# A change to a kernel

A Trainium2 kernel in raw Bass. Each change is traced through the code before it is run; then its result is given, and at the end why.

## The inputs

From the reference program:

~~~python
kernel_name = 'mk_adj_resnorm_d2_adj_r2_f76ee5'
~~~

The reference program's inputs, by name, type and shape:

~~~text
x: float32 [16, 512, 128]
adj: float32 [16, 512, 512]
nodemask: float32 [16, 512]
L0_gnn_weight: float32 [5, 128, 128]
L0_gnn_w_ih: float32 [384, 128]
L0_gnn_w_hh: float32 [384, 128]
L0_gnn_b_ih: float32 [384]
L0_gnn_b_hh: float32 [384]
L1_gnn_W1: float32 [5, 128, 256]
L1_gnn_b1: float32 [5, 256]
L1_gnn_W2: float32 [5, 256, 128]
L1_gnn_b2: float32 [5, 128]
L1_gnn_fusion_w: float32 [5]
~~~

## The kernel

This version passes the check below. Parts that the changes do not touch are left out, as marked.

~~~python
from contextlib import ExitStack
import concourse.bass as bass
from concourse import mybir
ALU = mybir.AluOpType
ACT = mybir.ActivationFunctionType
AX_X = mybir.AxisListType.X
F32 = mybir.dt.float32
F16 = mybir.dt.float16
U32 = mybir.dt.uint32
P = 128
B, N, D = 16, 512, 128
L = 5
NI = N // P
K = B * L
LAST = K - B
GROUPS = [list(range(25)), [0, 1, 2, 3, 4, 5, 6, 7, 8], [0, 9, 10, 11, 12, 13, 14],
          [6, 7, 8, 12, 13, 14], [3, 4, 5, 9, 10, 11]]
G = len(GROUPS)
HID = 256
NH = HID // P
Q = 4
S = P // Q
NC = B // Q
EPS = 1e-5
WARM_UP = 7
WSCALE = 1024.0
UNSCALE = 1.0 / WSCALE
MIDDLE = (14, 62)
SEGMENTS = [0, (1, 13), 13, MIDDLE, 62, 63, 64, 65, 66, 67, 68, 69, 70, (71, 79), 79]
assert (B, L) == (16, 5)
PARTS = [(0, 2), (2, 3), (3, 4)]
JOBS = G * len(PARTS)
PE_END = [("conv", 1), ("step", 80), ("conv", 2), ("step", 81)] + [("conv", t) for t in range(3, JOBS + 3)]
ACT_END = [("conv", 1), ("step", 80), ("conv", 2), ("conv", 3), ("conv", 4), ("conv", 5), ("block", 0), ("conv", 6),
# ... lines 35 to 37 left out
DVE_END = [("step", 80), ("step", 81), ("conv", 3), ("step", 82), ("conv", 4), ("step", 83)] + [
# ... lines 39 to 41 left out
    ("conv", t) for t in range(15, JOBS + 4)] + [("stats", 2), ("out", 2)]
def walk(eng, iteration, before=None):
    for seg in SEGMENTS:
        if isinstance(seg, int):
            if before and seg in before:
                before[seg]()
            iteration(seg, seg)
        else:
            with eng.Fori(seg[0], seg[1] - 3, 4) as k0:
                for j in range(4):
                    iteration(k0 + j, seg[0] + j)
def finish(order, iteration, **parts):
    for what, n in order:
        if what == "step":
            iteration(n, n)
        else:
            parts[what](n)
def job_of(j):
    return (j % G, *PARTS[j // G])
def members_of(g, flat):
    rows = S if max(GROUPS[g]) >= S // 2 else S // 2
    return flat.rearrange("p (x n) -> p x n", n=S)[:, :, 0:rows]
def graph_of(k):
    return k % B if isinstance(k, int) else (k & (B - 1))
def layer_of(k):
    return k // B if isinstance(k, int) else (k >> 4)
def half(k):
    return k // 2 if isinstance(k, int) else (k >> 1)
def quarter(k):
    return k // 4 if isinstance(k, int) else (k >> 2)
def runs_of(members):
    runs = []
    for m in members:
        if runs and runs[-1][-1] == m - 1:
            runs[-1].append(m)
        else:
            runs.append([m])
    return runs
def one(i):
    return slice(i, i + 1) if isinstance(i, int) else bass.ds(i, 1)
def graph_net_kernel(nc, x, adj, nodemask, weight, w_ih, w_hh, b_ih, b_hh, W1, b1, W2, b2, fusion_w, out):
    ctx = ExitStack()
    with ctx:
        def sb(name, shape, dt):
            return ctx.enter_context(nc.sbuf_tensor(name, shape, dt))
        def pb(name, shape):
            return ctx.enter_context(nc.psum_tensor(name, shape, F32))
        def sem(name):
            return ctx.enter_context(nc.semaphore(name))
        A16 = sb("A16", [P, B, NI, N], F16)
        HT = sb("HT", [P, B, 2, N], F16)
        H = sb("H", [P, B, N], F32)
        AS = sb("AS", [P, 2, NI, N], F32)
        XS = sb("XS", [P, 4, NI, D], F32)
        NAT = sb("NAT", [P, 2, 2, NI, D], F16)
        AG = sb("AG", [P, 2, 2, N], F16)
        HF = sb("HF", [P, 2, N], F32)
        Y = sb("Y", [P, 4, NI, D], F32)
        R = sb("R", [P, N], F32)
        Z = sb("Z", [P, N], F32)
        T = sb("T", [P, N], F32)
        NN = sb("NN", [P, N], F32)
        E = sb("E", [P, N], F32)
        WC = sb("WC", [P, L, 2, 3, D], F16)
        WH = sb("WH", [P, 2, 3, D], F16)
        BRZ = sb("BRZ", [P, 2], F32)
        BHN = sb("BHN", [P, 1], F32)
        IDF = sb("IDF", [P, P], F32)
        I32 = sb("I32", [P, S], F32)
        rows_m, rows_i, rows_h, rows_1 = 0, B * NI, B * NI + 3, B * NI + 6
        ROWS = sb("ROWS", [rows_1 + G * NH, P], F32)
        COLS = sb("COLS", [P, rows_1 + G * NH], F32)
        MASK = COLS[:, 0:rows_i].rearrange("p (b i) -> p b i", b=B)
        BI = COLS[:, rows_i:rows_h]
        BH = COLS[:, rows_h:rows_1]
        B1 = COLS[:, rows_1:].rearrange("p (g j) -> p g j", g=G)
        ST = sb("ST", [P, NI, 6], F32)
        MV = sb("MV", [P, 4 + len(PARTS), NI, 2], F32)
        VE = sb("VE", [P, 4 + len(PARTS), NI + 1], F32)
        RS = sb("RS", [P, 4 + len(PARTS), NI + 1], F32)
        NB = sb("NB", [P, 4, NI], F32)
        NHALF = sb("NHALF", [P, G * NC], F32)
        BD = sb("BD", [P, G, NC, Q, S], F32)
        X1 = sb("X1", [P, NC, D], F32)
        CM = sb("CM", [P, G, S], F32)
        CMT = sb("CMT", [P, G, S], F32)
        FW = sb("FW", [P, G], F32)
        FS = sb("FS", [P, 4], F32)
        MS = sb("MS", [P, G], F32)
        DEG = sb("DEG", [P, 3, G * NC], F32)
        DG = [DEG[:, i, :] for i in range(3)]
        scr = A16[:, B - 4:B, :, :].rearrange("p b i n -> p (b i n)").bitcast(F32)
        off = [0]
        def scratch(n):
            off[0] += n
            assert off[0] <= 4 * NI * N // 2
            return scr[:, off[0] - n:off[0]]
        WL = scratch(L * D).rearrange("p (l e) -> p l e", l=L)
        WLT = scratch(L * D).rearrange("p (l e) -> p l e", l=L)
        WI = scratch(3 * D).rearrange("p (g e) -> p g e", g=3)
        WHS = scratch(3 * D).rearrange("p (g e) -> p g e", g=3)
        WIT = scratch(3 * D)
        y_flat = Y[:, :, :, :].rearrange("p s i d -> p (s i d)")
        y_end = G * NC * S
        AM = y_flat[:, 0:y_end].rearrange("p (g c m) -> p g c m", g=G, c=NC)
        AT = y_flat[:, y_end:2 * y_end].rearrange("p (g c m) -> p g c m", g=G, c=NC)
        AB = y_flat[:, 2 * y_end:2 * y_end + NC * S].rearrange("p (c m) -> p c m", c=NC)
        AMF = y_flat[:, 0:y_end].rearrange("p (x m) -> p x m", m=S)
# ... lines 150 to 154 left out
        YM = as_flat[:, w_end:w_end + NI * D].rearrange("p (i d) -> p i d", i=NI)
        lateA = A16[:, :, :, :].rearrange("p b i n -> p (b i n)").bitcast(F32)
        YT = lateA[:, 0:G * N].rearrange("p (g n) -> p g n", g=G)
        H1 = lateA[:, G * N:3 * G * N].rearrange("p (g j n) -> p g j n", g=G, j=NH)
        S2 = lateA[:, 3 * G * N:4 * G * N].rearrange("p (g c e) -> p g c e", g=G, c=NC)
        U = lateA[:, 4 * G * N:(4 * G + 2) * N].rearrange("p (s c e) -> p s c e", s=2, c=NC)
        FU = lateA[:, (4 * G + 2) * N:(4 * G + 3) * N].rearrange("p (c e) -> p c e", c=NC)
        ZO = lateA[:, (4 * G + 3) * N:(4 * G + 4) * N].rearrange("p (c e) -> p c e", c=NC)
# ... lines 163 to 165 left out
        pIN = pb("pIN", [P, N])
# ... lines 167 to 169 left out
        MERGE = (pF, pAG, pR, pHN, pZ)
# ... lines 171 to 174 left out
        ld_r = sem("ld_r")
        ld_c = sem("ld_c")
        ld_f = sem("ld_f")
        ld_g = sem("ld_g")
# ... lines 179 to 189 left out
        chain = sem("chain")
        deg_v = sem("deg_v")
        BD_STEPS = 4 + Q
        bd_p = sem("bd_p")
        am_p = sem("am_p")
        nat_hi = sem("nat_hi")
        nat_lo = sem("nat_lo")
        a_cast = sem("a_cast")
        turn = [sem(f"turn{i}") for i in range(2)]
        hm = sem("hm")
        ag_mm = sem("ag_mm")
        ag_hi = sem("ag_hi")
        ag_lo = sem("ag_lo")
        r_mm = sem("r_mm")
        in_mm = sem("in_mm")
        z_mm = sem("z_mm")
        sig_r = sem("sig_r")
        sig_z = sem("sig_z")
        t_v = sem("t_v")
        u_v = sem("u_v")
        n_a = sem("n_a")
        d_v = sem("d_v")
        e_v = sem("e_v")
        h_v = sem("h_v")
        h_hi = sem("h_hi")
        h_lo = sem("h_lo")
        f_mm = sem("f_mm")
        f_ym = sem("f_ym")
        f_y = sem("f_y")
        f_st = sem("f_st")
        f_mv = sem("f_mv")
        f_var = sem("f_var")
        f_rs = sem("f_rs")
        f_nb = sem("f_nb")
# ... lines 224 to 239 left out
        def _(sp):
            def load_x(slot, b):
                sp.dma_start(XS[:, slot, :, :],
                             x[one(b), :, :].rearrange("b (i p) d -> p (b i) d", p=P)).then_inc(ld_x[slot], 16)
            def load_a(slot, b):
                sp.dma_start(AS[:, slot, :, :],
                             adj[one(b), :, :].rearrange("b (i p) n -> p (b i) n", p=P)).then_inc(ld_a[slot], 16)
            sp.dma_start(WI, w_ih.rearrange("(g c) d -> c g d", c=P)).then_inc(ld_w, 16)
            sp.dma_start(WHS, w_hh.rearrange("(g c) d -> c g d", c=P)).then_inc(ld_w, 16)
# ... lines 249 to 258 left out
            def transpose_x(b, s):
                sp.wait_ge(nat_lo, b + 1)
                sp.dma_start_transpose(HT[:, one(b), :, :].rearrange("p b h (i n) -> p (b h i) n", i=NI),
                                       NAT[:, s % 2, :, :, :].rearrange("p h i d -> p (h i d)"))\
                    .then_inc(turn[s % 2], 16)
            def transpose_h(k, s, b):
                sp.wait_ge(ag_mm, k - 1)
                sp.dma_start_transpose(NAT[:, s % 2, :, :, :].rearrange("p h i d -> p (h i) d"),
                                       HT[:, one(b), :, :].rearrange("p b h n -> p (b h n)"))\
                    .then_inc(turn[s % 2], 16)
            def next_a(k, s):
                sp.wait_ge(a_cast, k - 1)
                load_a(s % 2, k)
            def next_x(k, s):
                sp.wait_ge(nat_lo, k - 3)
                load_x(s % 4, k)
            def late_loads():
                for b in range(4):
                    sp.wait_ge(nat_lo, B - 3 + b)
                    load_x(b, b)
                for q in range(Q):
                    sp.dma_start(AB[S * q:S * q + S, :, :],
                                 adj.rearrange("(c q) n m -> q n c m", q=Q)[q, 0:S, :, 0:S]).then_inc(ld_c, 16)
                sp.wait_ge(a_cast, B)
                sp.dma_start(W1S, W1.rearrange("g d e -> d g e")).then_inc(ld_g, 16)
                sp.dma_start(W2S, W2.rearrange("g (j h) e -> h g j e", j=NH)).then_inc(ld_g, 16)
                sp.dma_start(B2S, b2.partition_broadcast(P)).then_inc(ld_g, 16)
            def store_y(b, slot):
                if isinstance(b, int) and b >= B - 2:
                    sp.wait_ge(f_dn, b - (B - 3))
                else:
                    sp.wait_ge(f_on, b + 1)
                sp.dma_start(out[one(b), S:P, :].rearrange("b p d -> p (b d)"),
                             Y[S:P, slot, 0, :]).then_inc(st_y[slot], 16)
                sp.dma_start(out[one(b), P:N, :].rearrange("b (i p) d -> p (b i) d", p=P),
                             Y[:, slot, 1:NI, :]).then_inc(st_y[slot], 16)
            def next_x_again(f, slot):
                sp.wait_ge(f_y, f + 1)
                load_x(slot, f + 4)
# ... lines 298 to 340 left out
            for slot in range(4):
                sp.wait_ge(st_y[slot], 32 * (B // 4))
            sp.wait_ge(st_z, 16 * NC)
        @block.gpsimd
        def _(pool):
            nc.gpsimd.memset(IDF[:, :], 0.0).then_inc(ident, 1)
            pool.wait_ge(ident, 1)
            nc.gpsimd.affine_select(out=IDF[:, :], in_=IDF[:, :], compare_op=ALU.not_equal, fill=1.0,
                                    base=0, pattern=[[-1, P]], channel_multiplier=1).then_inc(ident, 1)
            nc.gpsimd.memset(NHALF[:, :], -0.5)
            nc.gpsimd.memset(CM[:, :, :], 0.0).then_inc(masks0, 1)
            pool.wait_ge(masks0, 1)
            for g, members in enumerate(GROUPS):
                for run in runs_of(members):
                    last = nc.gpsimd.memset(CM[:, g, run[0]:run[-1] + 1], 1.0)
            last.then_inc(masks0, 1)
            def natural_lo(k, s):
                pool.wait_ge(nat_hi, k + 1)
                nc.gpsimd.tensor_tensor(NAT[:, s % 2, 1, :, :], XS[:, s % 4, :, :], NAT[:, s % 2, 0, :, :],
                                        ALU.subtract).then_inc(nat_lo, 1)
            def iteration(k, s):
                if LAST <= s - 1 < K - 1:
                    pool.wait_ge(n_a, k)
                    pool.wait_ge(h_v, k - 1)
                    nc.gpsimd.tensor_tensor(E[:, :], H[:, one(graph_of(k - 1)), :], NN[:, :],
                                            ALU.subtract).then_inc(d_v, 1)
                if s + 3 < B:
                    natural_lo(k + 3, s + 3)
                if s + 2 < B:
                    b = graph_of(k + 2)
                    pool.wait_ge(turn[s % 2], 16 * (half(k + 2) + 1))
                    nc.gpsimd.tensor_tensor(H[:, one(b), :], HT[:, one(b), 0, :], HT[:, one(b), 1, :],
                                            ALU.add).then_inc(hm, 1)
                if LAST <= s - 3 < K - 1:
                    f, slot = k - 3 - LAST, (s - 3) % 4
                    pool.wait_ge(f_ym, f + 1)
                    if s - 3 >= LAST + 4:
                        pool.wait_ge(st_y[slot], 32 * quarter(f))
                    pool.wait_ge(ld_x[slot], 16 * (B // 4) + 16 * (quarter(f) + 1))
                    nc.gpsimd.tensor_tensor(Y[:, slot, :, :], YM[:, :, :], XS[:, slot, :, :],
                                            ALU.add).then_inc(f_y, 1)
                if LAST <= s - 4 < K:
                    f, w = k - 4 - LAST, (s - 4) % 4
                    pool.wait_ge(f_var, f + 1)
                    nc.gpsimd.tensor_tensor(RS[:, w, :], VE[:, w, :], NHALF[:, 0:NI + 1], ALU.pow).then_inc(f_rs, 1)
            natural_lo(0, 0)
            natural_lo(1, 1)
            natural_lo(2, 2)
            for b in range(2):
                pool.wait_ge(turn[b], 16)
                nc.gpsimd.tensor_tensor(H[:, b, :], HT[:, b, 0, :], HT[:, b, 1, :], ALU.add).then_inc(hm, 1)
            def prepare_adjacency():
                g_ = nc.gpsimd
                n = [0]
                def link(ins):
                    n[0] += 1
                    ins.then_inc(bd_p, 1)
                    pool.wait_ge(bd_p, n[0])
                pool.wait_ge(ld_c, 16 * Q)
                for g in range(G):
                    last = g_.tensor_tensor(AM[:, g, :, :], AB[:, :, :],
                                            CM[:, g:g + 1, :].to_broadcast([P, NC, S]), ALU.mult)
                link(last)
                link(g_.tensor_tensor(AMF, AMF, I32[:, None, :].to_broadcast([P, G * NC, S]), ALU.add))
                g_.memset(BD[:, :, :, :, :].rearrange("p g c q s -> p (g c q s)"), 0.0).then_inc(am_p, 1)
                pool.wait_ge(deg_v, 1)
                link(g_.tensor_tensor(DG[1], DG[0], NHALF[:, :], ALU.pow))
                link(g_.tensor_tensor(DG[2], DG[2], DG[1], ALU.mult))
                g_.tensor_tensor(AMF, AMF, DG[2][:, :, None].to_broadcast([P, G * NC, S]), ALU.mult).then_inc(am_p, 1)
                pool.wait_ge(deg_v, 2)
                pool.wait_ge(am_p, 2)
                for q in range(Q):
                    rows = slice(S * q, S * q + S)
                    link(g_.tensor_tensor(BD[rows, :, :, q, :].rearrange("p g c s -> p (g c) s"),
                                            AT[rows, :, :, :].rearrange("p g c m -> p (g c) m"),
                                            DG[2][rows, :, None].to_broadcast([S, G * NC, S]), ALU.mult))
                assert n[0] == BD_STEPS
            walk(pool, iteration, {62: prepare_adjacency})
            for k in range(K, K + 4):
                iteration(k, k)
            for part, (c0, c1) in enumerate(PARTS):
                pool.wait_ge(z_v, 3 * part + 3)
                nc.gpsimd.tensor_tensor(RS[:, 4 + part, c0:c1], VE[:, 4 + part, c0:c1], NHALF[:, c0:c1],
                                        ALU.pow).then_inc(z_p, 1)
        @block.tensor
        def _(pe):
            mm = nc.tensor.matmul
            pe.wait_ge(ident, 2)
            for _ in range(WARM_UP):
                mm(pAG[:, 0:P], IDF[:, :], IDF[:, :], start=True, stop=True)
            pe.wait_ge(ld_w, 16 * 2)
            for g in range(3):
                nc.tensor.transpose(pR[:, g * D:(g + 1) * D], WI[:, g, :], IDF[:, :])
            last = None
            for g in range(3):
                last = nc.tensor.transpose(pZ[:, g * D:(g + 1) * D], WHS[:, g, :], IDF[:, :])
            last.then_inc(prep_t, 1)
            pe.wait_ge(ld_l, 16)
            for l in range(4):
                nc.tensor.transpose(pIN[:, l * D:(l + 1) * D], WL[:, l, :], IDF[:, :])
            nc.tensor.transpose(pHN[:, 0:D], WL[:, 4, :], IDF[:, :]).then_inc(prep_t, 1)
            def aggregate(k, s):
                b = graph_of(k)
                if s < B - 1:
                    pe.wait_ge(nat_lo, k + 1)
                    pe.wait_ge(a_cast, k + 1)
                else:
                    if s == B - 1:
                        pe.wait_ge(nat_lo, B)
# ... lines 450 to 453 left out
                for h in range(2):
                    for i in range(NI):
                        last = mm(pA2[:, s % 2, :], NAT[:, s % 2, h, i, :], A16[:, one(b), i, :],
                                  start=(h == 0 and i == 0), stop=(h == 1 and i == NI - 1))
                last.then_inc(ag_mm, 1)
            def split_product(bank, w_hi, w_lo, v_hi, v_lo, start, stop):
                mm(bank[:, :], w_hi, v_hi, start=start, stop=False)
                mm(bank[:, :], w_hi, v_lo, start=False, stop=False)
                return mm(bank[:, :], w_lo, v_hi, start=False, stop=stop)
            def gates(k, s, between):
                b = graph_of(k)
                l = layer_of(k) if MIDDLE[0] <= s < MIDDLE[1] else s // B
                ht = [HT[:, one(b), h, :] for h in range(2)]
                pe.wait_ge(turn[s % 2], 16 * (half(k) + 1))
                if s == 0:
# ... lines 469 to 475 left out
                if s > 0:
                    pe.wait_ge(sig_z, k)
                split_product(pZ, WH[:, 0, 1, :], WH[:, 1, 1, :], ht[0], ht[1], True, False)
                between()
                ag = [AG[:, s % 2, h, :] for h in range(2)]
                def wc(h, g):
                    if isinstance(l, int):
                        return WC[:, l, h, g, :]
                    return WC[:, one(l), h, g, :].rearrange("p l d -> p (l d)")
                pe.wait_ge(ag_lo, k + 1)
                split_product(pR, wc(0, 0), wc(1, 0), ag[0], ag[1], False, True).then_inc(r_mm, 1)
                if s > 0:
                    pe.wait_ge(u_v, k)
                split_product(pIN, wc(0, 2), wc(1, 2), ag[0], ag[1], True, True).then_inc(in_mm, 1)
                split_product(pZ, wc(0, 1), wc(1, 1), ag[0], ag[1], False, True).then_inc(z_mm, 1)
            def back(k, s):
                pe.wait_ge(h_v, k + 1)
                if s > LAST:
                    pe.wait_ge(f_ym, k - LAST)
                for i in range(NI):
                    last = nc.tensor.transpose(pF[:, i * P:(i + 1) * P], HF[:, s % 2, i * P:(i + 1) * P], IDF[:, :])
                last.then_inc(f_mm, 1)
            def iteration(k, s):
                if s + 1 < K:
                    aggregate(k + 1, s + 1)
                if s < K:
                    gates(k, s, lambda: back(k - 2, s - 2) if s - 2 >= LAST else None)
                elif s - 2 < K:
                    back(k - 2, s - 2)
            pe.wait_ge(prep_v, 1)
            for l in range(L):
                if l == 3:
                    pe.wait_ge(prep_v, 2)
                mm(MERGE[l][:, 0:3 * D], WLT[:, l, :], WIT, start=True, stop=True).then_inc(prep_t, 1)
            aggregate(0, 0)
            pe.wait_ge(ld_r, 16 * 4)
            rows = ROWS.shape[0]
            nc.tensor.transpose(pIN[:, 0:rows], ROWS[:, :], IDF[0:rows, 0:rows]).then_inc(prep_t, 1)
            banks_s, banks_d = (pHN, pIN), (pA2[:, 0, :], pA2[:, 1, :])
            def conv_a(j):
                g, c0, c1 = job_of(j)
                if j == 0:
                    pe.wait_ge(ld_g, 48)
                    pe.wait_ge(bd_p, BD_STEPS)
                if g == 0:
                    pe.wait_ge(f_nb, Q * c1)
                if j >= 1:
                    pe.wait_ge(c_ae, j)
                for c in range(c0, c1):
                    last = mm(members_of(g, pAG[:, c * P:(c + 1) * P]), X1[:, c, :],
                              members_of(g, BD[:, g, c, :, :].rearrange("p q n -> p (q n)")),
                              start=True, stop=True)
                last.then_inc(c_a, 1)
            def conv_b(j):
                g, c0, c1 = job_of(j)
                pe.wait_ge(c_ae, j + 1)
                for h, bank in enumerate((pR, pZ)):
                    if j == 0:
                        pe.wait_ge((sig_r, sig_z)[h], K)
                    if j >= 1:
                        pe.wait_ge(c_be, NH * (j - 1) + h + 1)
                    mm(members_of(g, bank[:, c0 * P:c1 * P]), W1S[:, g, h * P:(h + 1) * P],
                       members_of(g, YT[:, g, c0 * P:c1 * P]), start=True, stop=True).then_inc(c_b, 1)
            def conv_s(j):
                g, c0, c1 = job_of(j)
                pe.wait_ge(c_be, NH * (j + 1))
                if j == 0:
                    pe.wait_ge(u_v, K)
                if j >= 2:
                    pe.wait_ge(c_se, j - 1)
# ... lines 546 to 551 left out
            def conv_d(j):
                g, c0, c1 = job_of(j)
                pe.wait_ge(c_se, j + 1)
                if j >= 2:
                    pe.wait_ge(c_u, j - 1)
                bank = banks_d[j % 2]
                for c in range(c0, c1):
                    last = mm(bank[:, c * P:(c + 1) * P], BD[:, g, c, :, :].rearrange("p q n -> p (q n)"),
                              S2[:, g, c, :], start=True, stop=True)
                last.then_inc(c_d, 1)
            def conv_turn(t):
                for fn, lag in ((conv_b, 1), (conv_a, 0), (conv_s, 2), (conv_d, 3)):
                    if 0 <= t - lag < JOBS:
                        fn(t - lag)
# ... lines 566 to 568 left out
        def _(act):
            def natural_hi(k, s):
                act.wait_ge(ld_x[s % 4], 16 * (quarter(k) + 1))
                if s >= 2:
                    act.wait_ge(ag_mm, k - 1)
                    act.wait_ge(turn[s % 2], 16 * half(k))
                nc.scalar.activation(NAT[:, s % 2, 0, :, :], XS[:, s % 4, :, :], ACT.Copy).then_inc(nat_hi, 1)
            def aggregated_hi(k, s):
                act.wait_ge(ag_mm, k + 1)
                if s >= 2:
                    act.wait_ge(z_mm, k - 1)
                nc.scalar.activation(AG[:, s % 2, 0, :], pA2[:, s % 2, :], ACT.Copy).then_inc(ag_hi, 1)
            def state_hi(k, s):
                act.wait_ge(h_v, k + 1)
                b = graph_of(k)
                nc.scalar.activation(HT[:, one(b), 0, :], H[:, one(b), :], ACT.Copy).then_inc(h_hi, 1)
            def normalise(k, s, blocks=range(NI)):
                if 0 in blocks:
                    act.wait_ge(f_nb, k - LAST + 1)
                w = s % 4
                for i in blocks:
                    last = nc.scalar.activation(Y[:, w, i, :], Y[:, w, i, :], ACT.Identity,
                                                bias=NB[:, w, i:i + 1], scale=RS[:, w, i:i + 1])
                if NI - 1 in blocks:
                    last.then_inc(f_on, 1)
            def iteration(k, s):
                if s + 1 < K:
                    aggregated_hi(k + 1, s + 1)
                if s + 3 < B:
                    natural_hi(k + 3, s + 3)
                if LAST <= s - 5 < K:
                    normalise(k - 5, s - 5)
                if s < K:
                    act.wait_ge(r_mm, k + 1)
                    if s > 0:
                        act.wait_ge(t_v, k)
                    nc.scalar.activation(R[:, :], pR[:, :], ACT.Sigmoid, bias=BRZ[:, 0:1], scale=UNSCALE)\
                        .then_inc(sig_r, 1)
                if s < K:
                    if 0 <= s - 1 < LAST:
                        state_hi(k - 1, s - 1)
                    act.wait_ge(z_mm, k + 1)
                    if s > 0:
                        act.wait_ge(e_v, k)
                    nc.scalar.activation(Z[:, :], pZ[:, :], ACT.Sigmoid, bias=BRZ[:, 1:2], scale=UNSCALE)\
                        .then_inc(sig_z, 1)
                    act.wait_ge(u_v, k + 1)
                    if s > 0:
                        act.wait_ge(h_v, k)
                    nc.scalar.activation(NN[:, :], T[:, :], ACT.Tanh, bias=BI[:, 2:3], scale=UNSCALE)\
                        .then_inc(n_a, 1)
            act.dma_start(FW[:, :], fusion_w.partition_broadcast(P)).then_inc(ld_f, 16)
            for b in range(2):
                act.dma_start(XS[:, b, :, :], x[b, :, :].rearrange("(i p) d -> p i d", p=P)).then_inc(ld_x[b], 16)
            act.wait_ge(fw_max, 1)
            nc.scalar.activation(FW[:, :], FW[:, :], ACT.Exp, bias=FS[:, 0:1], scale=1.0).then_inc(prep_a, 1)
            natural_hi(0, 0)
            natural_hi(1, 1)
            act.wait_ge(prep_t, 1)
            nc.scalar.activation(WH[:, 0, :, :].rearrange("p g d -> p (g d)"), pZ[:, 0:3 * D], ACT.Copy,
                                 scale=WSCALE).then_inc(w_hi, 1)
            for l in range(L):
                act.wait_ge(prep_t, 3 + l)
                nc.scalar.activation(WC[:, l, 0, :, :].rearrange("p g d -> p (g d)"), MERGE[l][:, 0:3 * D],
                                     ACT.Copy, scale=WSCALE).then_inc(w_hi, 1)
            aggregated_hi(0, 0)
            natural_hi(2, 2)
            act.wait_ge(cols_v, 1)
            def conv_turn(t):
                if 0 <= t - 1 < JOBS:
                    j = t - 1
                    g, c0, c1 = job_of(j)
                    for h, bank in enumerate((pR, pZ)):
                        act.wait_ge(c_b, NH * j + h + 1)
                        nc.scalar.activation(members_of(g, H1[:, g, h, c0 * P:c1 * P]),
                                             members_of(g, bank[:, c0 * P:c1 * P]), ACT.Relu,
                                             bias=B1[:, g, h:h + 1]).then_inc(c_be, 1)
                if 0 <= t < JOBS:
                    g, c0, c1 = job_of(t)
                    act.wait_ge(c_a, t + 1)
                    nc.scalar.activation(members_of(g, YT[:, g, c0 * P:c1 * P]),
                                         members_of(g, pAG[:, c0 * P:c1 * P]), ACT.Copy).then_inc(c_ae, 1)
                if 0 <= t - 2 < JOBS:
                    j = t - 2
                    g, c0, c1 = job_of(j)
                    act.wait_ge(c_s, j + 1)
                    nc.scalar.activation(S2[:, g, c0:c1, :].rearrange("p c e -> p (c e)"),
                                         (pHN, pIN)[j % 2][:, c0 * P:c1 * P], ACT.Copy).then_inc(c_se, 1)
            def block_of(n):
                k = K - 4 + n // NI
                normalise(k, k, [n % NI])
# ... lines 660 to 662 left out
        def _(dve):
            v = nc.vector
            links = [0]
            def link(ins):
                links[0] += 1
                ins.then_inc(chain, 1)
                dve.wait_ge(chain, links[0])
            def cast_adjacency(k, s):
                dve.wait_ge(ld_a[s % 2], 16 * (half(k) + 1))
                v.tensor_scalar(A16[:, one(graph_of(k)), :, :].rearrange("p b i n -> p (b i n)"),
                                AS[:, s % 2, :, :].rearrange("p i n -> p (i n)"), 0.0, None,
                                ALU.not_equal).then_inc(a_cast, 1)
            def aggregated_lo(k, s):
                dve.wait_ge(ag_hi, k + 1)
                v.tensor_tensor(AG[:, s % 2, 1, :], pA2[:, s % 2, :], AG[:, s % 2, 0, :],
                                ALU.subtract).then_inc(ag_lo, 1)
            dve.wait_ge(ld_f, 16)
            link(v.tensor_reduce(FS[:, 1:2], FW[:, :], AX_X, ALU.max))
            v.tensor_scalar(FS[:, 0:1], FS[:, 1:2], -1.0, None, ALU.mult).then_inc(fw_max, 1)
            dve.wait_ge(prep_a, 1)
            link(v.tensor_reduce(FS[:, 2:3], FW[:, :], AX_X, ALU.add))
# ... lines 684 to 687 left out
            dve.wait_ge(prep_t, 2)
            v.tensor_copy(WLT[:, 0:4, :].rearrange("p l d -> p (l d)"), pIN[:, :]).then_inc(prep_v, 1)
            v.tensor_copy(WLT[:, 4, :], pHN[:, 0:D])
            def split_lo(dst_hi, dst_lo, bank):
                src = bank[:, 0:3 * D].rearrange("p (g d) -> p g d", g=3)
                return v.scalar_tensor_tensor(out=dst_lo, in0=src, scalar=WSCALE, in1=dst_hi,
                                              op0=ALU.mult, op1=ALU.subtract)
# ... lines 695 to 703 left out
            dve.wait_ge(prep_t, 3 + L)
            link(v.tensor_copy(COLS[:, :], pIN[:, 0:COLS.shape[1]]))
            v.tensor_tensor(BRZ[:, :], BI[:, 0:2], BH[:, 0:2], ALU.add)
            v.tensor_scalar(BHN[:, :], BH[:, 2:3], WSCALE, None, ALU.mult).then_inc(cols_v, 1)
            aggregated_lo(0, 0)
            cast_adjacency(2, 2)
            for q in range(Q):
                v.tensor_copy(I32[S * q:S * q + S, :], IDF[S * q:S * q + S, S * q:S * q + S])
            def residual_stats(k, s):
                if LAST <= s - 3 < K:
                    f = k - 3 - LAST
                    dve.wait_ge(f_y, f + 1)
                    for i in range(NI):
                        last = v.bn_stats(ST[:, i, :], Y[:, (s - 3) % 4, i, :])
                    last.then_inc(f_st, 1)
            def layer_norm_scale(k, s):
                if LAST <= s - 4 < K:
                    f, w, n = k - 4 - LAST, (s - 4) % 4, (s - 4) % 4
                    dve.wait_ge(f_rs, f + 1)
                    v.scalar_tensor_tensor(out=NB[:, w, :], in0=MV[:, w, :, 0], scalar=-1.0, in1=RS[:, w, 0:NI],
                                           op0=ALU.mult, op1=ALU.mult)
                    v.tensor_scalar(X1[S * n:S * n + S, one(quarter(f)), :], Y[0:S, n, 0:1, :],
                                    MV[0:S, w, 0, 0:1], RS[0:S, w, NI:NI + 1],
                                    ALU.subtract, ALU.mult).then_inc(f_nb, 1)
            def iteration(k, s):
                if 0 <= s - 1 < K:
                    j, b = k - 1, graph_of(k - 1)
                    h_in = H[:, one(b), :]
                    h_out = H[:, one(b), :] if s - 1 < LAST else HF[:, (s - 1) % 2, :]
                    if s - 1 < LAST or s - 1 == K - 1:
                        dve.wait_ge(n_a, j + 1)
                    if s < B - 1:
                        dve.wait_ge(hm, B if s == B - 2 else j + 1)
                    if s - 1 < LAST or s - 1 == K - 1:
                        v.tensor_tensor(E[:, :], h_in, NN[:, :], ALU.subtract).then_inc(d_v, 1)
                if s + 1 < K:
                    aggregated_lo(k + 1, s + 1)
                if 0 <= s - 1 < K:
                    dve.wait_ge(d_v, j + 1)
                    dve.wait_ge(sig_z, j + 1)
                    v.tensor_tensor(E[:, :], E[:, :], Z[:, :], ALU.mult).then_inc(e_v, 1)
                if 0 <= s - 1 < K:
                    dve.wait_ge(e_v, j + 1)
                    if s - 1 >= LAST + 2:
                        dve.wait_ge(f_mm, j - LAST - 1)
                    v.tensor_tensor(h_out, E[:, :], NN[:, :], ALU.add).then_inc(h_v, 1)
                if s < K:
                    residual_stats(k, s)
                if s < K:
                    dve.wait_ge(sig_r, k + 1)
                    if s > 0:
                        dve.wait_ge(n_a, k)
                    v.scalar_tensor_tensor(out=T[:, :], in0=pHN[:, :], scalar=BHN[:, 0:1], in1=R[:, :],
                                           op0=ALU.add, op1=ALU.mult).then_inc(t_v, 1)
                if s < K:
                    dve.wait_ge(t_v, k + 1)
                    dve.wait_ge(in_mm, k + 1)
                    v.tensor_tensor(T[:, :], pIN[:, :], T[:, :], ALU.add).then_inc(u_v, 1)
                if 0 <= s - 1 < LAST:
                    b = graph_of(k - 1)
                    dve.wait_ge(h_hi, k)
                    v.tensor_tensor(HT[:, one(b), 1, :], H[:, one(b), :], HT[:, one(b), 0, :],
                                    ALU.subtract).then_inc(h_lo, 1)
                if LAST <= s - 2 < K:
                    f = k - 2 - LAST
# ... lines 769 to 771 left out
                    v.tensor_tensor(YM[:, :, :], pF[:, :].rearrange("p (i d) -> p i d", i=NI),
                                    MASK[:, one(f), :].rearrange("p b i -> p i b").to_broadcast([P, NI, D]),
                                    ALU.mult).then_inc(f_ym, 1)
                if s - 2 == K - 1:
                    slot = (s - 2) % 4
# ... lines 777 to 779 left out
                    dve.wait_ge(st_y[slot], 32 * (B // 4 - 1))
                    v.tensor_tensor(Y[:, slot, :, :], YM[:, :, :], XS[:, slot, :, :], ALU.add).then_inc(f_y, 1)
                if s >= K:
                    residual_stats(k, s)
# ... lines 784 to 789 left out
                if LAST <= s - 3 < K:
# ... lines 791 to 795 left out
                    v.tensor_scalar(VE[:, w, 0:NI], MV[:, w, :, 1], 1.0 + EPS, EPS * EPS, ALU.mult, ALU.add)
                    v.tensor_scalar(VE[:, w, NI:NI + 1], MV[:, w, 0:1, 1], EPS, None, ALU.add).then_inc(f_var, 1)
                if s >= K:
                    layer_norm_scale(k, s)
            def sum_degrees():
                dve.wait_ge(am_p, 1)
                link(v.tensor_reduce(DG[0], AMF, AX_X, ALU.add))
                link(v.tensor_scalar(DG[2], DG[0], 0.0, None, ALU.is_equal))
                v.tensor_tensor(DG[0], DG[0], DG[2], ALU.add)
                link(v.tensor_scalar(DG[1], DG[2], -1.0, 1.0, ALU.mult, ALU.add))
                v.tensor_copy(DG[2], DG[1]).then_inc(deg_v, 1)
            def transpose_adjacency():
                dve.wait_ge(am_p, 2)
                v.transpose(AT.rearrange("p g c m -> p (g c m)").bitcast(U32),
                            AM.rearrange("p g c m -> p (g c m)").bitcast(U32)).then_inc(deg_v, 1)
                link(v.transpose(CMT[:, :, :].bitcast(U32).rearrange("p g s -> p (g s)"),
                                 CM[:, :, :].bitcast(U32).rearrange("p g s -> p (g s)")))
                link(v.tensor_tensor(MS[:, :], FW[:, :], CMT[:, :, 0], ALU.mult))
            def scale_biases():
                dve.wait_ge(ld_g, 48)
                for g in range(G):
                    last = v.tensor_scalar(B2S[:, g, :], B2S[:, g, :], MS[:, g:g + 1], None, ALU.mult)
                link(last)
            def conv_turn(t):
                if 0 <= t - 3 < JOBS:
# ... lines 821 to 825 left out
                    v.scalar_tensor_tensor(out=U[:, j % 2, c0:c1, :],
                                           in0=pA2[:, j % 2, c0 * P:c1 * P].rearrange("p (c e) -> p c e", e=D),
                                           scalar=MS[:, g:g + 1],
                                           in1=B2S[:, g:g + 1, :].to_broadcast([P, c1 - c0, D]),
                                           op0=ALU.mult, op1=ALU.add).then_inc(c_u, 1)
                if 0 <= t - 4 < JOBS:
                    j = t - 4
# ... lines 833 to 837 left out
                    v.scalar_tensor_tensor(out=fused, in0=U[:, j % 2, c0:c1, :], scalar=0.0,
                                           in1=X1[:, c0:c1, :] if g == 0 else fused,
                                           op0=ALU.max, op1=ALU.add).then_inc(c_f, 1)
            def normalise(k):
                w = k % 4
                for i in range(NI):
                    last = v.tensor_scalar(Y[:, w, i, :], Y[:, w, i, :], MV[:, w, i, 0:1], RS[:, w, i:i + 1],
                                           ALU.subtract, ALU.mult)
                last.then_inc(f_dn, 1)
            def stats_of(part):
                c0, c1 = PARTS[part]
                dve.wait_ge(c_f, G * (part + 1))
                for c in range(c0, c1):
                    last = v.bn_stats(ST[:, c, :], FU[:, c, :])
                last.then_inc(z_v, 1)
                dve.wait_ge(z_v, 3 * part + 1)
                for c in range(c0, c1):
                    last = v.bn_aggr(MV[:, 4 + part, c, :], ST[:, c, :])
                last.then_inc(z_v, 1)
                dve.wait_ge(z_v, 3 * part + 2)
                v.tensor_scalar(VE[:, 4 + part, c0:c1], MV[:, 4 + part, c0:c1, 1], EPS, None, ALU.add).then_inc(z_v, 1)
            def out_of(part):
                c0, c1 = PARTS[part]
                dve.wait_ge(z_p, part + 1)
                for c in range(c0, c1):
                    last = v.tensor_scalar(ZO[:, c, :], FU[:, c, :], MV[:, 4 + part, c, 0:1], RS[:, 4 + part, c:c + 1],
                                           ALU.subtract, ALU.mult)
                last.then_inc(z_o, 1)
            walk(dve, iteration, {63: sum_degrees, 64: transpose_adjacency, 65: scale_biases})
            finish(DVE_END, iteration, conv=conv_turn, normalise=normalise, stats=stats_of,
                   out=out_of)
_INS = ['x', 'adj', 'nodemask', 'L0_gnn_weight', 'L0_gnn_w_ih', 'L0_gnn_w_hh', 'L0_gnn_b_ih', 'L0_gnn_b_hh',
        'L1_gnn_W1', 'L1_gnn_b1', 'L1_gnn_W2', 'L1_gnn_b2', 'L1_gnn_fusion_w']
def kernel(**inputs):
    import numpy as _np
    import concourse.bacc as _bacc
    from concourse.bass_utils import run_bass_kernel_spmd as _run
    nc = _bacc.Bacc("TRN2", target_bir_lowering=False, num_devices=1)
    arrays, args = {}, []
    for name in _INS:
        a = _np.ascontiguousarray(inputs[name])
        arrays[f"in_{name}_dram"] = a
        args.append(nc.dram_tensor(f"in_{name}_dram", a.shape, mybir.dt.from_np(a.dtype), kind="ExternalInput").ap())
    args.append(nc.dram_tensor("out_dram", (B, N, D), F32, kind="ExternalOutput").ap())
# ... lines 882 to 885 left out
~~~

## The check

Each version is built for the chip and then run in the instruction-level simulator with its race detector on. The run must end, and the outputs must be finite and agree with the reference within bounds. A version can fail by a data race, a semaphore race, a deadlock, NaN or inf, wrong values, a read of memory that it has not written, or a refusal by the build. The simulator fills memory that was never written with NaN and refuses most reads of bytes that still belong to an earlier tile.

## Change 1, to the kernel above

~~~diff
--- before.py
+++ after.py
@@ -100,8 +100,7 @@
         R = sb("R", [P, N], F32)
         Z = sb("Z", [P, N], F32)
         T = sb("T", [P, N], F32)
-        NN = sb("NN", [P, N], F32)
-        E = sb("E", [P, N], F32)
+        ZH = sb("ZH", [P, N], F32)
         WC = sb("WC", [P, L, 2, 3, D], F16)
         WH = sb("WH", [P, 2, 3, D], F16)
         BRZ = sb("BRZ", [P, 2], F32)
@@ -208,7 +207,7 @@
         t_v = sem("t_v")
         u_v = sem("u_v")
         n_a = sem("n_a")
-        d_v = sem("d_v")
+        zh_p = sem("zh_p")
         e_v = sem("e_v")
         h_v = sem("h_v")
         h_hi = sem("h_hi")
@@ -359,13 +358,16 @@
                 nc.gpsimd.tensor_tensor(NAT[:, s % 2, 1, :, :], XS[:, s % 4, :, :], NAT[:, s % 2, 0, :, :],
                                         ALU.subtract).then_inc(nat_lo, 1)
             def iteration(k, s):
-                if LAST <= s - 1 < K - 1:
-                    pool.wait_ge(n_a, k)
-                    pool.wait_ge(h_v, k - 1)
-                    nc.gpsimd.tensor_tensor(E[:, :], H[:, one(graph_of(k - 1)), :], NN[:, :],
-                                            ALU.subtract).then_inc(d_v, 1)
                 if s + 3 < B:
                     natural_lo(k + 3, s + 3)
+                if s < K:
+                    if s < B:
+                        pool.wait_ge(hm, k + 1)
+                    if s > 0:
+                        pool.wait_ge(h_v, k)
+                    pool.wait_ge(sig_z, k + 1)
+                    nc.gpsimd.tensor_tensor(ZH[:, :], Z[:, :], H[:, one(graph_of(k)), :],
+                                            ALU.mult).then_inc(zh_p, 1)
                 if s + 2 < B:
                     b = graph_of(k + 2)
                     pool.wait_ge(turn[s % 2], 16 * (half(k + 2) + 1))
@@ -389,33 +391,43 @@
             for b in range(2):
                 pool.wait_ge(turn[b], 16)
                 nc.gpsimd.tensor_tensor(H[:, b, :], HT[:, b, 0, :], HT[:, b, 1, :], ALU.add).then_inc(hm, 1)
-            def prepare_adjacency():
+            links = [0]
+            def link(ins):
+                links[0] += 1
+                ins.then_inc(bd_p, 1)
+                pool.wait_ge(bd_p, links[0])
+            def prepare_adjacency(k):
                 g_ = nc.gpsimd
-                n = [0]
-                def link(ins):
-                    n[0] += 1
-                    ins.then_inc(bd_p, 1)
-                    pool.wait_ge(bd_p, n[0])
-                pool.wait_ge(ld_c, 16 * Q)
-                for g in range(G):
-                    last = g_.tensor_tensor(AM[:, g, :, :], AB[:, :, :],
-                                            CM[:, g:g + 1, :].to_broadcast([P, NC, S]), ALU.mult)
-                link(last)
-                link(g_.tensor_tensor(AMF, AMF, I32[:, None, :].to_broadcast([P, G * NC, S]), ALU.add))
-                g_.memset(BD[:, :, :, :, :].rearrange("p g c q s -> p (g c q s)"), 0.0).then_inc(am_p, 1)
-                pool.wait_ge(deg_v, 1)
-                link(g_.tensor_tensor(DG[1], DG[0], NHALF[:, :], ALU.pow))
-                link(g_.tensor_tensor(DG[2], DG[2], DG[1], ALU.mult))
-                g_.tensor_tensor(AMF, AMF, DG[2][:, :, None].to_broadcast([P, G * NC, S]), ALU.mult).then_inc(am_p, 1)
-                pool.wait_ge(deg_v, 2)
-                pool.wait_ge(am_p, 2)
-                for q in range(Q):
-                    rows = slice(S * q, S * q + S)
-                    link(g_.tensor_tensor(BD[rows, :, :, q, :].rearrange("p g c s -> p (g c) s"),
-                                            AT[rows, :, :, :].rearrange("p g c m -> p (g c) m"),
-                                            DG[2][rows, :, None].to_broadcast([S, G * NC, S]), ALU.mult))
-                assert n[0] == BD_STEPS
-            walk(pool, iteration, {62: prepare_adjacency})
+                if k == 61:
+                    g_.memset(BD[:, :, :, :, :].rearrange("p g c q s -> p (g c q s)"), 0.0)
+                elif k == 62:
+                    pool.wait_ge(ld_c, 16 * Q)
+                    for g in range(G):
+                        last = g_.tensor_tensor(AM[:, g, :, :], AB[:, :, :],
+                                                CM[:, g:g + 1, :].to_broadcast([P, NC, S]), ALU.mult)
+                    link(last)
+                elif k == 63:
+                    ins = g_.tensor_tensor(AMF, AMF, I32[:, None, :].to_broadcast([P, G * NC, S]), ALU.add)
+                    ins.then_inc(am_p, 1)
+                elif k == 65:
+                    pool.wait_ge(deg_v, 1)
+                    link(g_.tensor_tensor(DG[1], DG[0], NHALF[:, :], ALU.pow))
+                    link(g_.tensor_tensor(DG[2], DG[2], DG[1], ALU.mult))
+                    g_.tensor_tensor(AMF, AMF, DG[2][:, :, None].to_broadcast([P, G * NC, S]), ALU.mult)\
+                        .then_inc(am_p, 1)
+                elif k == 66:
+                    pool.wait_ge(deg_v, 2)
+                    pool.wait_ge(am_p, 2)
+                    pool.wait_ge(zh_p, k)
+                    for q in range(Q):
+                        rows = slice(S * q, S * q + S)
+                        link(g_.tensor_tensor(BD[rows, :, :, q, :].rearrange("p g c s -> p (g c) s"),
+                                              AT[rows, :, :, :].rearrange("p g c m -> p (g c) m"),
+                                              DG[2][rows, :, None].to_broadcast([S, G * NC, S]), ALU.mult))
+                    assert links[0] == BD_STEPS - 1
+            for k in range(K):
+                prepare_adjacency(k)
+                iteration(k, k)
             for k in range(K, K + 4):
                 iteration(k, k)
             for part, (c0, c1) in enumerate(PARTS):
@@ -485,7 +497,7 @@
                 pe.wait_ge(ag_lo, k + 1)
                 split_product(pR, wc(0, 0), wc(1, 0), ag[0], ag[1], False, True).then_inc(r_mm, 1)
                 if s > 0:
-                    pe.wait_ge(u_v, k)
+                    pe.wait_ge(h_v, k)
                 split_product(pIN, wc(0, 2), wc(1, 2), ag[0], ag[1], True, True).then_inc(in_mm, 1)
                 split_product(pZ, wc(0, 1), wc(1, 1), ag[0], ag[1], False, True).then_inc(z_mm, 1)
             def back(k, s):
@@ -516,7 +528,7 @@
                 g, c0, c1 = job_of(j)
                 if j == 0:
                     pe.wait_ge(ld_g, 48)
-                    pe.wait_ge(bd_p, BD_STEPS)
+                    pe.wait_ge(bd_p, BD_STEPS - 1)
                 if g == 0:
                     pe.wait_ge(f_nb, Q * c1)
                 if j >= 1:
@@ -609,13 +621,12 @@
                         state_hi(k - 1, s - 1)
                     act.wait_ge(z_mm, k + 1)
                     if s > 0:
+                        act.wait_ge(zh_p, k)
                         act.wait_ge(e_v, k)
                     nc.scalar.activation(Z[:, :], pZ[:, :], ACT.Sigmoid, bias=BRZ[:, 1:2], scale=UNSCALE)\
                         .then_inc(sig_z, 1)
                     act.wait_ge(u_v, k + 1)
-                    if s > 0:
-                        act.wait_ge(h_v, k)
-                    nc.scalar.activation(NN[:, :], T[:, :], ACT.Tanh, bias=BI[:, 2:3], scale=UNSCALE)\
+                    nc.scalar.activation(pIN[:, :], T[:, :], ACT.Tanh, bias=BI[:, 2:3], scale=UNSCALE)\
                         .then_inc(n_a, 1)
             act.dma_start(FW[:, :], fusion_w.partition_broadcast(P)).then_inc(ld_f, 16)
             for b in range(2):
@@ -728,25 +739,18 @@
             def iteration(k, s):
                 if 0 <= s - 1 < K:
                     j, b = k - 1, graph_of(k - 1)
-                    h_in = H[:, one(b), :]
                     h_out = H[:, one(b), :] if s - 1 < LAST else HF[:, (s - 1) % 2, :]
-                    if s - 1 < LAST or s - 1 == K - 1:
-                        dve.wait_ge(n_a, j + 1)
-                    if s < B - 1:
-                        dve.wait_ge(hm, B if s == B - 2 else j + 1)
-                    if s - 1 < LAST or s - 1 == K - 1:
-                        v.tensor_tensor(E[:, :], h_in, NN[:, :], ALU.subtract).then_inc(d_v, 1)
+                    dve.wait_ge(n_a, j + 1)
+                    v.scalar_tensor_tensor(out=pIN[:, :], in0=Z[:, :], scalar=1.0, in1=pIN[:, :],
+                                           op0=ALU.subtract, op1=ALU.mult).then_inc(e_v, 1)
                 if s + 1 < K:
                     aggregated_lo(k + 1, s + 1)
                 if 0 <= s - 1 < K:
-                    dve.wait_ge(d_v, j + 1)
-                    dve.wait_ge(sig_z, j + 1)
-                    v.tensor_tensor(E[:, :], E[:, :], Z[:, :], ALU.mult).then_inc(e_v, 1)
-                if 0 <= s - 1 < K:
                     dve.wait_ge(e_v, j + 1)
+                    dve.wait_ge(zh_p, j + 1)
                     if s - 1 >= LAST + 2:
                         dve.wait_ge(f_mm, j - LAST - 1)
-                    v.tensor_tensor(h_out, E[:, :], NN[:, :], ALU.add).then_inc(h_v, 1)
+                    v.tensor_tensor(h_out, ZH[:, :], pIN[:, :], ALU.subtract).then_inc(h_v, 1)
                 if s < K:
                     residual_stats(k, s)
                 if s < K:
@@ -863,7 +867,7 @@
                     last = v.tensor_scalar(ZO[:, c, :], FU[:, c, :], MV[:, 4 + part, c, 0:1], RS[:, 4 + part, c:c + 1],
                                            ALU.subtract, ALU.mult)
                 last.then_inc(z_o, 1)
-            walk(dve, iteration, {63: sum_degrees, 64: transpose_adjacency, 65: scale_biases})
+            walk(dve, iteration, {64: sum_degrees, 65: transpose_adjacency, 66: scale_biases})
             finish(DVE_END, iteration, conv=conv_turn, normalise=normalise, stats=stats_of,
                    out=out_of)
 _INS = ['x', 'adj', 'nodemask', 'L0_gnn_weight', 'L0_gnn_w_ih', 'L0_gnn_w_hh', 'L0_gnn_b_ih', 'L0_gnn_b_hh',
~~~

### Trace

**Step 1. The hunks in order.**
- Buffers: `NN` and `E` go, `ZH` [128, 512] F32 comes. SBUF shrinks by 2 KiB a partition.
- Semaphores: `d_v` goes, `zh_p` comes.
- GpSimd iteration: the E subtract of the last layer goes. `ZH = Z * H` for every s < 80 comes, with waits on `hm`, `h_v`, `sig_z`.
- `prepare_adjacency` is spread over k = 61, 62, 63, 65, 66, and the GpSimd loop is unrolled. `bd_p` has one step fewer; `am_p` moves.
- TensorE: the `pIN` product waits `h_v >= k` instead of `u_v >= k`. `conv_a` waits `BD_STEPS - 1`.
- ScalarE: Z also waits `zh_p`; Tanh goes to `pIN`; its `h_v` wait goes.
- VectorE: `(Z - 1) * pIN` in place, then `ZH - pIN`. Waits on `hm`, `d_v`, `sig_z` go.
- The adjacency hooks on VectorE move to 64, 65, 66.

**Step 2. Is the algebra the same?** Before, h' = (h - n)z + n. Now ZH = zh, and `pIN` becomes (z - 1)n, so `ZH - pIN` = zh + (1 - z)n. These are equal. Tanh keeps `scale=UNSCALE` and its bias.

**Step 3. Are the operands legal?** ScalarE writes fp32 to PSUM, a 4-byte dtype, as the Trainium skill's PSUM page requires. That page allows a VectorE instruction one tensor input from PSUM. The first has Z in SBUF and `pIN`; the second has `ZH` in SBUF and `pIN`. GpSimd reads `Z` and `H` and writes `ZH`, all SBUF. Nothing is refused.

**Step 4. Who touches bank `pIN`, and is each handover ordered?** Step k runs as follows.
- TensorE writes with start=True and increments `in_mm` to k+1.
- VectorE reads it into T after `in_mm >= k+1` and increments `u_v`.
- ScalarE waits `u_v >= k+1`, then writes tanh and increments `n_a`.
- VectorE in iteration k+1 waits `n_a >= k+1`, rewrites in place, increments `e_v`, waits `e_v >= k+1`, reads, and increments `h_v` to k+1.
- TensorE in gates(k+1) waits `h_v >= k+1` before the next product.

The chain is closed, and no two engines meet in the bank. The dropped `u_v` wait is implied by `h_v`. The dropped Tanh wait on `h_v >= k` follows from `u_v`, through `in_mm`, through TensorE's wait on `h_v`.

**Step 5. Does the tail reuse `pIN` too early?** `conv_s(1)` takes `banks_s[1]` = `pIN`, and runs in conv turn 3. `PE_END` puts ("step", 81) before ("conv", 3). Step 81 runs `back(79, 79)`, whose `pe.wait_ge(h_v, k + 1)` asks for 80, after VectorE's last read of `pIN`. `conv_s(0)` uses `pHN` and waits `u_v >= 80`. The tail is ordered.

**Step 6. Z.** VectorE lost its `sig_z` wait. Tanh of step k follows the Z sigmoid on ScalarE's queue, which the skill calls strict FIFO, so does `n_a` cover Z's bytes? Tanh also needs `u_v`, which is no proof by itself. But there is a second route: the passing file hands off four activations by the increment of the last (`f_on` in `normalise`), with two DMAs together reading from all four. That relies on the same in-order completion, and the check accepts it. For overwriting, ScalarE waits `zh_p >= k` and `e_v >= k`, which cover both readers of step k-1.

**Step 7. ZH and H.** GpSimd writes ZH of step k after `h_v >= k`, so VectorE has read step k-1's. VectorE reads after `zh_p >= j+1`. H for graph k: at k = 0, `hm >= 1` is met by the prologue's two increments. At k = 13, 2 + 13 = 15 are issued and 14 are asked. At k = 15, 16 are asked and 16 issued. For k >= 16, H was written by step k-16, covered by `h_v >= k`. VectorE overwrites H after `zh_p`, which stands behind `hm`, so the removed `hm` wait is carried. ScalarE's `state_hi` overwrite of HT, read for `hm`, follows `h_v`, so it is behind too.

**Step 8. Can the queues block each other?** GpSimd at k waits `sig_z >= k+1`. That needs `z_mm >= k+1`, which needs `h_v >= k`, made by VectorE iteration k, which needs `zh_p >= k`, made by GpSimd iteration k-1. It also needs `ag_lo` for k+1, fed by `aggregate(k+1)`, issued before gates(k). That needs `nat_lo >= k+2`, made in GpSimd iteration k-2. First trip: `natural_lo(3)` needs `nat_hi` 4, issued by ScalarE in iteration 0 after `ag_mm` 2, which needs `nat_lo` 2, from the prologue. Every dependency points backward.

In the last layer, k = 70: GpSimd's `f_y` for f = 3 now follows ZH(70). VectorE's `residual_stats` at 70 waits it, but `h_v` 70 is issued before that, so `sig_z` 71 does not hang on it. ScalarE's `normalise(65)` needs `f_nb` 2, whose `f_rs` 2 GpSimd makes in iteration 69. The order is acyclic. The place of `layer_norm_scale` for s < K lies in left-out lines.

**Step 9. Do the adjacency counts agree?** Links: one at k = 62, two at 65, four at 66, which is 7 = 8 - 1; the assertion and `conv_a` agree. `am_p` reaches 1 at 63 and 2 at 65. VectorE at 64 waits 1 and makes `deg_v` 1; GpSimd at 65 waits that and makes `am_p` 2; VectorE at 65 makes `deg_v` 2; GpSimd at 66 waits it. VectorE reaching hook 65 needs `zh_p` 64 from GpSimd iteration 63, already past. GpSimd iteration 65 needs `h_v` 65, which follows hook 65, which needs only GpSimd's work before iteration 65. No loop arises. Keys 64, 65, 66 are plain integers in `SEGMENTS`.

**Step 10. Is the unsignalled BD memset safe?** The GpSimd page warns that consecutive instructions are no barrier between cores. Each core's BD rows are its own partitions here, and `pool.wait_ge(zh_p, k)` at 66 waits ZH(65), issued later than the memset. TensorE reads after `bd_p >= 7`. The memset is covered.

**Step 11. Is Y reused too soon?** AM, AT and AB fill 1408 of Y's 2048 words. The first Y write is GpSimd k = 67, slot 0; AT's reads at 66 each end in `link`, and VectorE's reads of AM are behind `deg_v` 2. Through k = 79, the RS overwrites are now behind a stronger wait, `sig_z >= k+1`, than the old `n_a >= k`.

**Step 12. Turn semaphores.** Two transposes on one `turn` could mix their partial counts. The transpose of k+4 needs `nat_lo` k+5, made in GpSimd iteration k+1, after its wait for k+2's. That order is kept.

**Step 13. Weighing.** No fault was found. Whether a left-out line still names `E`, `NN` or `d_v` cannot be seen. The riskiest new access is ScalarE's Tanh into `pIN` beside TensorE's next product, closed by `pe.wait_ge(h_v, k)`; next is VectorE's read of Z behind `n_a` alone. The forecast is that the version passes.

Verdict before the run: it passes the check (chance of passing: 86 in 100).

### Result

The version passed the check. It also gave the right result on a Trainium2 chip.

## Why change 1 passed

A near version failed with a data race:

~~~text
RaceCondition: Serialization hazard (Pool instruction with Q7 core 2 reading SBUF partitions 32-47 then Pool instruction with Q7 core 0 reading SBUF partitions 32-47): the earlier instruction is Pool instruction #129 and engine Pool is only synchronized with Pool instructions through #128 when the current instruction issues; two Q7 cores both reading, or both writing, the same 16 SBUF partitions at the same time can corrupt data and hang the Pool engine (seen on trn2 hardware). Make the Pool engine wait for the earlier instruction's completion before it issues the current one.
Earlier instruction:
[cut]
~~~

From that version to this one:

~~~diff
--- before.py
+++ after.py
@@ -416,15 +416,14 @@
                     g_.tensor_tensor(AMF, AMF, DG[2][:, :, None].to_broadcast([P, G * NC, S]), ALU.mult)\
                         .then_inc(am_p, 1)
-                elif 67 <= k < 67 + Q:
-                    q = k - 67
-                    rows = slice(S * q, S * q + S)
-                    if q == 0:
-                        pool.wait_ge(deg_v, 2)
-                        pool.wait_ge(am_p, 2)
+                elif k == 66:
+                    pool.wait_ge(deg_v, 2)
+                    pool.wait_ge(am_p, 2)
                     pool.wait_ge(zh_p, k)
-                    link(g_.tensor_tensor(BD[rows, :, :, q, :].rearrange("p g c s -> p (g c) s"),
-                                          AT[rows, :, :, :].rearrange("p g c m -> p (g c) m"),
-                                          DG[2][rows, :, None].to_broadcast([S, G * NC, S]), ALU.mult))
-                    assert q < Q - 1 or links[0] == BD_STEPS - 1
+                    for q in range(Q):
+                        rows = slice(S * q, S * q + S)
+                        link(g_.tensor_tensor(BD[rows, :, :, q, :].rearrange("p g c s -> p (g c) s"),
+                                              AT[rows, :, :, :].rearrange("p g c m -> p (g c) m"),
+                                              DG[2][rows, :, None].to_broadcast([S, G * NC, S]), ALU.mult))
+                    assert links[0] == BD_STEPS - 1
             for k in range(K):
                 prepare_adjacency(k)
@@ -869,5 +868,5 @@
                                            ALU.subtract, ALU.mult)
                 last.then_inc(z_o, 1)
-            walk(dve, iteration, {65: sum_degrees, 67: transpose_adjacency, 68: scale_biases})
+            walk(dve, iteration, {64: sum_degrees, 65: transpose_adjacency, 66: scale_biases})
             finish(DVE_END, iteration, conv=conv_turn, normalise=normalise, stats=stats_of,
                    out=out_of)
~~~

The place most easily broken is the four row-slice multiplies into BD. A Pool compute instruction counts its Q7 cores from the operand's start partition. A slice starting at partition 32 therefore gives partitions 32-47 to core 0, while an instruction starting at 0 gives them to core 2. The message states the rule: Pool must wait for the earlier instruction's completion before it issues the later one.

The near version issued one slice per trip at k = 67 to 70, each behind `pool.wait_ge(zh_p, k)`. From s = 67, however, an iteration ends with more than ZH. The condition `LAST <= s - 3` first holds there, so the Y add follows ZH(67) with no Pool wait behind it. The slice at k = 68, start 32, then met it. Instruction #129 is likely that add and #128 likely ZH(67); the operand listing is cut.

This version does all four slices at k = 66. Iteration 65 ends with ZH(65), since 65 - 3 = 62 is below LAST = 64. `pool.wait_ge(zh_p, k)` with k = 66 therefore covers the last Pool instruction issued. Each slice's `link` waits before the next slice and before ZH(66). In the old kernel `pool.wait_ge(am_p, 2)` waited for the last Pool instruction before the slices.

The trace in hindsight. Step 10 came nearest: it quoted the deciding `zh_p` wait, but used it only for the memset and never asked about cores on shifted slices.

False in step 10: "Each core's BD rows are its own partitions here". For q = 1 core 0 writes rows 32-47, which core 2 cleared.

False in step 8: `ag_lo` "fed by `aggregate(k+1)`". Count k+1 comes from `aggregate(k)`; `aggregate(k+1)` matters because it stands earlier in TensorE's queue, and also because `aggregated_hi(k+1)` and `aggregated_lo(k+1)`, which it feeds, stand before `sig_z` k+1 and `h_v` k in their engines' queues.

Step 6 rested on a comparison with `f_on`. The pass settles for the checker that `n_a` suffices for Z. Step 5 (`conv_s`) and step 8 (`layer_norm_scale`) touched left-out lines. Step 13's doubt about leftover names is settled by the build.

To carry over. When Pool instructions with a nonzero start partition are moved between others that start at 0, check that Pool waits for the completion of the very last Pool instruction issued before them, on every trip, not merely for one named producer.
